# A change to a kernel

A Trainium2 kernel in Tile. Each change is traced through the code before it is run; then its result is given, and at the end why.

## The inputs

The reference program's inputs, by name, type and shape:

~~~text
L0_attn_x: float32 [8, 256, 128]
L0_attn_W_q: float32 [128, 128]
L0_attn_W_k: float32 [128, 128]
L0_attn_W_v: float32 [128, 128]
L0_ffn_Wr1: float32 [128, 64]
L0_ffn_br1: float32 [64]
L0_ffn_ln_scale: float32 [64]
L0_ffn_ln_bias: float32 [64]
L0_ffn_Wr2: float32 [64, 8]
L0_ffn_br2: float32 [8]
L0_ffn_W1: float32 [8, 128, 1024]
L0_ffn_b1: float32 [8, 1024]
L0_ffn_W2: float32 [8, 512, 128]
L0_ffn_b2: float32 [8, 128]
L1_attn_conv1_w: float32 [512, 1, 5]
L1_attn_conv1_b: float32 [512]
L1_attn_conv2_w: float32 [128, 4, 5]
L1_attn_conv2_b: float32 [128]
L1_attn_ln0_g: float32 [128]
L1_attn_ln0_b: float32 [128]
L1_attn_Wq: float32 [4, 128, 128]
L1_attn_bq: float32 [4, 128]
L1_attn_Wk: float32 [4, 128, 128]
L1_attn_bk: float32 [4, 128]
L1_attn_Wv: float32 [4, 128, 128]
L1_attn_bv: float32 [4, 128]
L1_attn_lnA_g: float32 [4, 128]
L1_attn_lnA_b: float32 [4, 128]
L1_attn_W1: float32 [128, 512]
L1_attn_b1: float32 [512]
L1_attn_W2: float32 [512, 128]
L1_attn_b2: float32 [128]
L1_attn_ln2_g: float32 [128]
L1_attn_ln2_b: float32 [128]
L1_ffn_w1_w: float32 [512, 128]
L1_ffn_w1_s: float32 [512]
L1_ffn_w2_w: float32 [512, 128]
L1_ffn_w2_s: float32 [512]
L1_ffn_h1_w: float32 [512, 512]
L1_ffn_h1_s: float32 [512]
L1_ffn_h2_w: float32 [512, 512]
L1_ffn_h2_s: float32 [512]
L1_ffn_w3_w: float32 [128, 512]
L1_ffn_w3_s: float32 [128]
~~~

## The kernel

This version passes the check below.

~~~python
from contextlib import ExitStack
import numpy as np
import concourse.bass as bass
import concourse.tile as tile
from concourse import mybir
from concourse._compat import with_exitstack
from concourse.masks import make_identity
F32 = mybir.dt.float32
I32 = mybir.dt.int32
AF = mybir.ActivationFunctionType
ALU = mybir.AluOpType
AX = mybir.AxisListType
PSUM = bass.MemoryType.PSUM
P = 128
B, N, D = 8, 256, 128
T = B * N
NB = 4
TB = T // NB
NT = TB // P
BB = TB // N
E, F = 8, 512
FC = F // P
R = 64
L, NH = 4, 16
HD = D // NH
J, KW = 4, 5
PADN = N + KW - 1
_COLS = [
    ("b1", E * 2 * FC), ("b2", E), ("conv1_w", J * KW), ("conv1_b", J), ("conv2_w", J * KW), ("conv2_b", 1),
    ("bq", L), ("fb1", FC), ("fb2", 1), ("w1_s", FC), ("w2_s", FC), ("h1_s", FC), ("h2_s", FC), ("w3_s", 1),
]
_ROWS = [
    ("br1", R), ("br2", E), ("ln0_g", D), ("ln0_b", D), ("lnA_g", L * D), ("lnA_b", L * D),
    ("bkv", L * 2 * D), ("ln2_g", D), ("ln2_b", D),
]
_TABS = [
    ("cosT", N), ("sinT", N), ("cos", N // P * D), ("ssin", N // P * D), ("rot", D), ("heads", D), ("head", NH), ("rev", E),
]
def _offsets(spec):
    at, found = 0, {}
    for name, n in spec:
        found[name] = (at, at + n)
        at += n
    return found, at
COLS, N_COLS = _offsets(_COLS)
ROWS, N_ROWS = _offsets(_ROWS)
TABS, N_TABS = _offsets(_TABS)
def _tables():
    inv = np.float32(1.0) / np.float32(10000.0) ** (np.arange(0, D, 2, dtype=np.float32) / np.float32(D))
    freqs = np.repeat(np.arange(N, dtype=np.float32)[:, None] * inv[None, :], 2, axis=-1).astype(np.float32)
    cos, sin = np.cos(freqs), np.sin(freqs)
    ssin = sin * np.where(np.arange(D) % 2 == 0, -1.0, 1.0).astype(np.float32)
    rot = np.zeros((D, D), np.float32)
    even = np.arange(0, D, 2)
    rot[even + 1, even] = -1.0
    rot[even, even + 1] = 1.0
    head = (np.arange(D)[:, None] // HD == np.arange(NH)[None, :]).astype(np.float32)
    heads = np.repeat(head, HD, axis=1) / np.float32(N)
    def by_token(a):
        return a.reshape(N // P, P, D).transpose(1, 0, 2).reshape(P, -1)
    parts = {
        "cosT": cos.T, "sinT": sin.T, "cos": by_token(cos), "ssin": by_token(ssin), "rot": rot, "heads": heads,
        "head": head, "rev": np.tile(np.arange(E, 0, -1, dtype=np.float32), (P, 1)),
    }
    tabs = np.concatenate([parts[n] for n, _ in _TABS], axis=1).astype(np.float32)
    sel = np.zeros((E, E, P), np.float32)
    sel[np.arange(E), np.arange(E), :] = 1.0
    return np.ascontiguousarray(tabs), sel
@with_exitstack
def tile_network(ctx: ExitStack, tc: tile.TileContext, a: dict, out: bass.AP):
    nc = tc.nc
    const = ctx.enter_context(tc.tile_pool(name="const", bufs=1))
    stream = ctx.enter_context(tc.tile_pool(name="stream", bufs=12))
    feat = ctx.enter_context(tc.tile_pool(name="feat", bufs=8))
    hidp = ctx.enter_context(tc.tile_pool(name="hid", bufs=3))
    tmpp = ctx.enter_context(tc.tile_pool(name="tmp", bufs=10))
    expp = ctx.enter_context(tc.tile_pool(name="experts", bufs=3))
    small = ctx.enter_context(tc.tile_pool(name="small", bufs=4))
    psp = ctx.enter_context(tc.tile_pool(name="ps", bufs=8, space=PSUM))
    def res():
        return stream.tile([P, NT, D], F32, tag="res", name="res")
    def featT():
        return feat.tile([P, TB], F32, tag="featT", name="featT")
    def hidden():
        return hidp.tile([P, J * BB * PADN], F32, tag="hid", name="hid")
    def tmp():
        return tmpp.tile([P, TB], F32, tag="tmp", name="tmp")
    def ps():
        return psp.tile([P, TB], F32, tag="ps", name="ps")
    def by_tile(ap, n=NT):
        return ap.rearrange("p (i d) -> p i d", i=n)
    def load(shape, src, tag, eng=None):
        t = const.tile(shape, F32, tag=tag, name=tag)
        (eng or nc.sync).dma_start(out=t, in_=src)
        return t
    ident = const.tile([P, P], F32, tag="ident", name="ident")
    make_identity(nc, ident)
    xs = []
    for blk in range(NB):
        x = res()
        nc.sync.dma_start(
            out=x, in_=a["x"][blk * TB : (blk + 1) * TB, :].rearrange("(i p) d -> p i d", p=P)
        )
        xs.append(x)
    wqkv = load([P, 3 * D], a["wqkv"], "wqkv", nc.gpsimd)
    wr1 = load([P, R], a["Wr1"], "wr1", nc.gpsimd)
    wr2 = load([R, E], a["Wr2"], "wr2", nc.gpsimd)
    lnr = load([R, 2], a["lnr"], "lnr", nc.gpsimd)
    cols = load([P, N_COLS], a["cols"], "cols", nc.gpsimd)
    rows = load([P, N_ROWS], a["rows"].partition_broadcast(P), "rows", nc.gpsimd)
    sel = load([E, E, P], a["sel"], "sel", nc.gpsimd)
    tabs = load([P, N_TABS], a["tabs"], "tabs", nc.gpsimd)
    experts = {}
    def load_expert(e):
        w1 = expp.tile([P, 2 * F], F32, tag="w1", name="w1")
        w2 = expp.tile([P, FC, D], F32, tag="w2", name="w2")
        nc.sync.dma_start(out=w1, in_=a["W1"][e])
        nc.sync.dma_start(out=w2, in_=a["W2"][e].rearrange("(c p) d -> p c d", p=P))
        experts[e] = (w1, w2)
    for e in range(2):
        load_expert(e)
    wq = load([P, L, D], a["Wq"].rearrange("l d c -> d l c"), "wq", nc.gpsimd)
    wkv = const.tile([P, L, 2, D], F32, tag="wkv", name="wkv")
    nc.gpsimd.dma_start(out=wkv[:, :, 0, :], in_=a["Wk"].rearrange("l d c -> d l c"))
    nc.gpsimd.dma_start(out=wkv[:, :, 1, :], in_=a["Wv"].rearrange("l d c -> d l c"))
    fw1 = load([P, F], a["fW1"], "fw1", nc.gpsimd)
    fw2 = load([P, FC, D], a["fW2"].rearrange("(c p) d -> p c d", p=P), "fw2", nc.gpsimd)
    g1 = load([P, F], a["w1T"], "g1", nc.gpsimd)
    g2 = load([P, F], a["w2T"], "g2", nc.gpsimd)
    gh1 = load([P, FC, F], a["h1T"].rearrange("(c p) o -> p c o", p=P), "gh1", nc.gpsimd)
    gh2 = load([P, FC, F], a["h2T"].rearrange("(c p) o -> p c o", p=P), "gh2", nc.gpsimd)
    g3 = load([P, FC, D], a["w3T"].rearrange("(c p) o -> p c o", p=P), "g3", nc.gpsimd)
    ones = const.tile([P, P], F32, tag="ones", name="ones")
    nc.gpsimd.memset(ones, 1.0 / N)
    def col(name, i=0):
        at = COLS[name][0] + i
        return cols[:, at : at + 1]
    def row(name, i=0, n=None):
        at, end = ROWS[name]
        n = n or end - at
        return rows[:, at + i * n : at + (i + 1) * n]
    def tab(name):
        return tabs[:, TABS[name][0] : TABS[name][1]]
    diag = const.tile([P, J * KW, P], F32, tag="diag", name="diag")
    for i in range(J * KW):
        nc.gpsimd.tensor_scalar_mul(diag[:, i, :], ident, col("conv1_w", i))
    def rsqrt(src, n, op, scalar):
        v = small.tile([P, n], F32, tag=f"rs_v{n}", name="rs_v")
        nc.vector.tensor_scalar(v, src, scalar, None, op)
        half = small.tile([P, n], I32, tag=f"rs_i{n}", name="rs_i")
        nc.vector.tensor_single_scalar(half, v.bitcast(I32), 1, ALU.logical_shift_right)
        y = small.tile([P, n], F32, tag=f"rs_y{n}", name="rs_y")
        nc.vector.tensor_scalar(y.bitcast(I32), half, -1.0, float(0x5F3759DF), ALU.mult, ALU.add)
        nc.vector.tensor_scalar(v, v, -0.5, None, ALU.mult)
        t = small.tile([P, n], F32, tag=f"rs_t{n}", name="rs_t")
        for _ in range(3):
            nc.vector.tensor_mul(t, y, v)
            nc.vector.tensor_mul(t, t, y)
            nc.vector.scalar_tensor_tensor(y, t, 1.5, y, ALU.add, ALU.mult)
        return y
    def layernorm(dst, src, eps, g=None, b=None):
        width = src.shape[-1]
        stats = small.tile([P, NT, 6], F32, tag="stats", name="stats")
        mv = small.tile([P, NT, 2], F32, tag="mv", name="mv")
        for i in range(NT):
            nc.vector.bn_stats(stats[:, i, :], src[:, i, :])
            nc.vector.bn_aggr(mv[:, i, :], stats[:, i, :])
        rstd = rsqrt(mv[:, :, 1], NT, ALU.add, eps)
        for i in range(NT):
            nc.vector.tensor_scalar(
                dst[:, i, :], src[:, i, :], mv[:, i, 0:1], rstd[:, i : i + 1], ALU.subtract, ALU.mult
            )
        if g is not None:
            shape = [P, NT, width]
            nc.vector.tensor_mul(dst, dst, g.unsqueeze(1).to_broadcast(shape))
            nc.gpsimd.tensor_add(dst, dst, b.unsqueeze(1).to_broadcast(shape))
    def transposed(src):
        p = ps()
        for i in range(NT):
            nc.tensor.transpose(p[:, i * P : (i + 1) * P], src[:, i, :], ident)
        return p
    def to_feat(src):
        p = transposed(src)
        t = featT()
        nc.scalar.copy(t, p)
        return t
    def to_tokens(srcT):
        p = ps()
        for i in range(NT):
            nc.tensor.transpose(p[:, i * P : (i + 1) * P], srcT[:, i * P : (i + 1) * P], ident)
        return by_tile(p)
    def dense(w, src, n_in=1):
        p = ps()
        for c in range(n_in):
            nc.tensor.matmul(p, lhsT=w(c), rhs=src(c), start=(c == 0), stop=(c == n_in - 1))
        return p
    def attention0(x):
        xT = to_feat(x)
        qkv = hidden()[:, : NT * 3 * D].rearrange("p (i s d) -> p i s d", i=NT, s=3)
        sums = small.tile([P, NT, 2], F32, tag="sums", name="sums")
        for i in range(NT):
            p = ps()
            nc.tensor.matmul(p[:, : 3 * D], lhsT=xT[:, i * P : (i + 1) * P], rhs=wqkv, start=True, stop=True)
            nc.scalar.copy(qkv[:, i].rearrange("p s d -> p (s d)"), p[:, : 3 * D])
        sq = hidden()[:, : NT * 2 * D].rearrange("p (i s d) -> p i s d", i=NT, s=2)
        for i in range(NT):
            nc.vector.tensor_mul(sq[:, i], qkv[:, i, 0:2, :], qkv[:, i, 0:2, :])
        nc.vector.tensor_reduce(sums, sq, AX.X, ALU.add)
        rn = rsqrt(sums.rearrange("p i s -> p (i s)"), 2 * NT, ALU.max, 1e-24)
        kv = by_tile(tmp())
        for i in range(NT):
            nc.vector.scalar_tensor_tensor(
                kv[:, i, :], qkv[:, i, 1, :], rn[:, 2 * i + 1 : 2 * i + 2], qkv[:, i, 2, :], ALU.mult, ALU.mult
            )
        feats = ps()
        tiles = NT // BB
        for b in range(BB):
            for i in range(tiles):
                nc.tensor.matmul(
                    feats[:, b * D : (b + 1) * D], lhsT=ones, rhs=kv[:, b * tiles + i, :],
                    start=(i == 0), stop=(i == tiles - 1),
                )
        s = by_tile(tmp())
        for i in range(NT):
            b = i // tiles
            nc.vector.scalar_tensor_tensor(
                s[:, i, :], qkv[:, i, 0, :], rn[:, 2 * i : 2 * i + 1], feats[:, b * D : (b + 1) * D], ALU.mult, ALU.mult
            )
        nc.vector.tensor_add(s, s, x)
        y = res()
        layernorm(y, s, 1e-5)
        return y
    xs = [attention0(x) for x in xs]
    logits = const.tile([P, NB * NT, E], F32, tag="logits", name="logits")
    xTs = [to_feat(x) for x in xs]
    def router(blk):
        p = ps()[:, : NT * R].rearrange("p (i r) -> p i r", i=NT)
        for i in range(NT):
            nc.tensor.matmul(p[:, i, :], lhsT=xTs[blk][:, i * P : (i + 1) * P], rhs=wr1, start=True, stop=True)
        h = tmp()[:, : NT * R].rearrange("p (i r) -> p i r", i=NT)
        nc.vector.tensor_add(h, p, row("br1").unsqueeze(1).to_broadcast([P, NT, R]))
        hn = tmp()[:, : NT * R].rearrange("p (i r) -> p i r", i=NT)
        layernorm(hn, h, 1e-6)
        pT = ps()
        for i in range(NT):
            nc.tensor.transpose(pT[:R, i * P : (i + 1) * P], hn[:, i, :], ident)
        hT = tmp()
        nc.scalar.activation(hT[:R, :], pT[:R, :], AF.Gelu_apprx_tanh, bias=lnr[:, 1:2], scale=lnr[:, 0:1])
        pl = ps()[:, : NT * E].rearrange("p (i e) -> p i e", i=NT)
        for i in range(NT):
            nc.tensor.matmul(pl[:, i, :], lhsT=hT[:R, i * P : (i + 1) * P], rhs=wr2, start=True, stop=True)
        nc.vector.tensor_add(
            logits[:, blk * NT : (blk + 1) * NT, :], pl, row("br2").unsqueeze(1).to_broadcast([P, NT, E])
        )
    for blk in range(NB):
        router(blk)
    NTT = NB * NT
    wide = [P, NTT, E]
    def every(name):
        return const.tile(wide, F32, tag=name, name=name)
    def each(name):
        return const.tile([P, NTT], F32, tag=name, name=name)
    def spread(v):
        return v.unsqueeze(2).to_broadcast(wide)
    probs, key, top1, top2, rest = every("probs"), every("key"), every("top1"), every("top2"), every("rest")
    m0, m1, m2, km, den = each("m0"), each("m1"), each("m2"), each("km"), each("den")
    rev = tab("rev").unsqueeze(1).to_broadcast(wide)
    nc.vector.tensor_reduce(m0, logits, AX.X, ALU.max)
    nc.vector.tensor_sub(probs, logits, spread(m0))
    nc.scalar.activation(probs, probs, AF.Exp)
    nc.vector.tensor_reduce(den, probs, AX.X, ALU.add)
    nc.vector.reciprocal(den, den)
    nc.vector.tensor_mul(probs, probs, spread(den))
    def top(dst, best, src):
        nc.vector.tensor_reduce(best, src, AX.X, ALU.max)
        nc.vector.tensor_tensor(key, src, spread(best), ALU.is_equal)
        nc.vector.tensor_mul(key, key, rev)
        nc.vector.tensor_reduce(km, key, AX.X, ALU.max)
        nc.vector.tensor_tensor(dst, key, spread(km), ALU.is_equal)
    top(top1, m1, probs)
    nc.vector.scalar_tensor_tensor(rest, top1, -2.0, probs, ALU.mult, ALU.add)
    top(top2, m2, rest)
    nc.vector.tensor_add(den, m1, m2)
    nc.vector.reciprocal(den, den)
    nc.vector.tensor_mul(m1, m1, den)
    nc.vector.tensor_mul(m2, m2, den)
    nc.vector.tensor_mul(top1, top1, spread(m1))
    nc.vector.tensor_mul(top2, top2, spread(m2))
    nc.vector.tensor_add(top1, top1, top2)
    maskT = const.tile([E, NB, TB], F32, tag="maskT", name="maskT")
    for blk in range(NB):
        p = ps()
        for i in range(NT):
            nc.tensor.transpose(p[:E, i * P : (i + 1) * P], top1[:, blk * NT + i, :], ident)
        nc.vector.tensor_copy(maskT[:, blk, :], p[:E, :])
    accs = [const.tile([P, TB], F32, tag=f"acc{blk}", name=f"acc{blk}") for blk in range(NB)]
    def expert_in(e, blk):
        w1, _ = experts[e]
        g = hidden()[:, : FC * TB].rearrange("p (c t) -> p c t", c=FC)
        for c in range(FC):
            p2 = dense(lambda _: w1[:, F + c * P : F + (c + 1) * P], lambda _: xTs[blk])
            p1 = dense(lambda _: w1[:, c * P : (c + 1) * P], lambda _: xTs[blk])
            gl = tmp()
            nc.scalar.activation(gl, p2, AF.Gelu_apprx_tanh, bias=col("b1", e * 2 * FC + FC + c))
            nc.vector.scalar_tensor_tensor(g[:, c, :], p1, col("b1", e * 2 * FC + c), gl, ALU.add, ALU.mult)
        return g
    def expert_out(e, blk, g):
        _, w2 = experts[e]
        mp = dense(lambda _: sel[:, e, :], lambda _: maskT[:, blk, :])
        m = tmp()
        nc.scalar.copy(m, mp)
        y = dense(lambda c: w2[:, c, :], lambda c: g[:, c, :], FC)
        if e == 0:
            nc.vector.scalar_tensor_tensor(accs[blk], y, col("b2", e), m, ALU.add, ALU.mult)
        else:
            ym = tmp()
            nc.vector.scalar_tensor_tensor(ym, y, col("b2", e), m, ALU.add, ALU.mult)
            nc.vector.tensor_add(accs[blk], accs[blk], ym)
    pending = None
    for e in range(E):
        if e + 2 < E:
            load_expert(e + 2)
        for blk in range(NB):
            g = expert_in(e, blk)
            if pending is not None:
                expert_out(*pending)
            pending = (e, blk, g)
    expert_out(*pending)
    def finish_experts(blk):
        s = by_tile(tmp())
        nc.vector.tensor_add(s, to_tokens(accs[blk]), xs[blk])
        y = res()
        layernorm(y, s, 1e-5)
        return y
    xs = [finish_experts(blk) for blk in range(NB)]
    def conv(x):
        xp = tmpp.tile([P, BB, PADN], F32, tag="xp", name="xp", bufs=2)
        h1 = hidden().rearrange("p (j b n) -> p j b n", j=J, b=BB)
        for t in (xp, h1):
            nc.gpsimd.memset(t[..., 0:2], 0.0)
            nc.gpsimd.memset(t[..., N + 2 : N + 4], 0.0)
        nc.scalar.copy(xp[:, :, 2 : N + 2], transposed(x).rearrange("p (b n) -> p b n", b=BB))
        for j in range(J):
            p = ps()
            for k in range(KW):
                nc.tensor.matmul(
                    p, lhsT=diag[:, j * KW + k, :], rhs=xp[:, :, k : k + N], start=(k == 0), stop=(k == KW - 1)
                )
            nc.scalar.activation(
                h1[:, j, :, 2 : N + 2], p.rearrange("p (b n) -> p b n", b=BB), AF.Gelu, bias=col("conv1_b", j)
            )
        acc = tmp()
        ab = acc.rearrange("p (b n) -> p b n", b=BB)
        for j in range(J):
            for k in range(KW):
                src, w = h1[:, j, :, k : k + N], col("conv2_w", j * KW + k)
                if j == k == 0:
                    nc.vector.tensor_scalar(ab, src, w, col("conv2_b"), ALU.mult, ALU.add)
                else:
                    nc.vector.scalar_tensor_tensor(ab, src, w, ab, ALU.mult, ALU.add)
        s = by_tile(tmp())
        nc.vector.tensor_add(s, to_tokens(acc), x)
        h = res()
        layernorm(h, s, 1e-12, row("ln0_g"), row("ln0_b"))
        return h
    hs = [conv(x) for x in xs]
    tiles = NT // BB
    per_batch = [P, BB, N]
    def linear_attention(l, h):
        hT = to_feat(h)
        q = tmp()
        nc.scalar.activation(q, dense(lambda _: wq[:, l, :], lambda _: hT), AF.Gelu, bias=col("bq", l))
        nc.gpsimd.tensor_scalar_add(q, q, 0.21)
        qr = tmp()
        qs = tmp()
        cosT = tab("cosT").unsqueeze(1).to_broadcast(per_batch)
        sinT = tab("sinT").unsqueeze(1).to_broadcast(per_batch)
        nc.gpsimd.tensor_mul(qr.rearrange("p (b n) -> p b n", b=BB), q.rearrange("p (b n) -> p b n", b=BB), cosT)
        nc.vector.tensor_mul(
            qs.rearrange("p (b n) -> p b n", b=BB),
            dense(lambda _: tab("rot"), lambda _: q).rearrange("p (b n) -> p b n", b=BB),
            sinT,
        )
        nc.vector.tensor_add(qr, qr, qs)
        kv = hidden()[:, : NT * 2 * D].rearrange("p (i s d) -> p i s d", i=NT, s=2)
        bkv = row("bkv", l, 2 * D).unsqueeze(1).to_broadcast([P, 2, 2 * D])
        for i in range(0, NT, 2):
            p = ps()
            for n in range(2):
                nc.tensor.matmul(
                    p[:, n * 2 * D : (n + 1) * 2 * D], lhsT=hT[:, (i + n) * P : (i + n + 1) * P],
                    rhs=wkv[:, l].rearrange("p s d -> p (s d)"), start=True, stop=True,
                )
            nc.vector.tensor_add(
                kv[:, i : i + 2].rearrange("p i s d -> p i (s d)"), p.rearrange("p (i c) -> p i c", i=2), bkv
            )
        k = tmp()
        nc.scalar.activation(by_tile(k), kv[:, :, 0, :], AF.Gelu)
        kr, ks = tmp(), tmp()
        kb = k.rearrange("p (b n) -> p b n", b=BB)
        cos = tab("cos").unsqueeze(1).to_broadcast(per_batch)
        nc.vector.scalar_tensor_tensor(kr.rearrange("p (b n) -> p b n", b=BB), kb, 0.21, cos, ALU.add, ALU.mult)
        pairs = k.rearrange("p (b n two) -> p b n two", b=BB, two=2)
        outs = ks.rearrange("p (b n two) -> p b n two", b=BB, two=2)
        ssin = tab("ssin").rearrange("p (n two) -> p n two", two=2)
        for side in range(2):
            nc.vector.scalar_tensor_tensor(
                outs[:, :, :, side], pairs[:, :, :, 1 - side], 0.21,
                ssin[:, :, side].unsqueeze(1).to_broadcast([P, BB, N // 2]), ALU.add, ALU.mult,
            )
        nc.gpsimd.tensor_add(kr, kr, ks)
        pm, pkv = ps(), ps()
        for b in range(BB):
            for i in range(tiles):
                t = b * tiles + i
                nc.tensor.matmul(
                    pm[:, b : b + 1], lhsT=k[:, t * P : (t + 1) * P], rhs=ones[:, 0:1],
                    start=(i == 0), stop=(i == tiles - 1),
                )
        for b in range(BB):
            for i in range(tiles):
                t = b * tiles + i
                nc.tensor.matmul(
                    pkv[:, b * D : (b + 1) * D], lhsT=kr[:, t * P : (t + 1) * P], rhs=kv[:, t, 1, :],
                    start=(i == 0), stop=(i == tiles - 1),
                )
        mean = small.tile([P, BB], F32, tag="mean", name="mean")
        nc.vector.tensor_scalar_add(mean, pm[:, :BB], 0.21)
        means = small.tile([P, BB, NH], F32, tag="means", name="means")
        for b in range(BB):
            nc.vector.tensor_scalar_mul(means[:, b, :], tab("head"), mean[:, b : b + 1])
        kvh = tmpp.tile([P, BB, D], F32, tag="kvh", name="kvh", bufs=3)
        nc.vector.tensor_mul(
            kvh, pkv[:, : BB * D].rearrange("p (b d) -> p b d", b=BB),
            tab("heads").unsqueeze(1).to_broadcast([P, BB, D]),
        )
        po, pd = ps(), ps()
        for i in range(NT):
            nc.tensor.matmul(
                pd[:, i * NH : (i + 1) * NH], lhsT=q[:, i * P : (i + 1) * P], rhs=means[:, i // tiles, :],
                start=True, stop=True,
            )
        for i in range(NT):
            nc.tensor.matmul(
                po[:, i * P : (i + 1) * P], lhsT=qr[:, i * P : (i + 1) * P], rhs=kvh[:, i // tiles, :],
                start=True, stop=True,
            )
        z = small.tile([P, NT * NH], F32, tag="z", name="z")
        nc.vector.tensor_scalar_add(z, pd[:, : NT * NH], 1e-6)
        nc.vector.reciprocal(z, z)
        s = tmp()
        nc.vector.tensor_mul(
            s.rearrange("p (h d) -> p h d", d=HD), po.rearrange("p (h d) -> p h d", d=HD),
            z.unsqueeze(2).to_broadcast([P, NT * NH, HD]),
        )
        s = by_tile(s)
        nc.vector.tensor_add(s, s, h)
        y = res()
        layernorm(y, s, 1e-12, row("lnA_g", l, D), row("lnA_b", l, D))
        return y
    for l in range(L):
        hs = [linear_attention(l, h) for h in hs]
    def ffn(h, x):
        hT = to_feat(h)
        f = hidden()[:, : FC * TB].rearrange("p (c t) -> p c t", c=FC)
        for c in range(FC):
            p = dense(lambda _: fw1[:, c * P : (c + 1) * P], lambda _: hT)
            nc.scalar.activation(f[:, c, :], p, AF.Gelu, bias=col("fb1", c))
        p = dense(lambda c: fw2[:, c, :], lambda c: f[:, c, :], FC)
        o = tmp()
        nc.scalar.activation(o, p, AF.Identity, bias=col("fb2"))
        s = by_tile(tmp())
        nc.vector.tensor_add(s, to_tokens(o), h)
        n = by_tile(tmp())
        layernorm(n, s, 1e-12, row("ln2_g"), row("ln2_b"))
        nc.vector.tensor_add(n, n, x)
        y = res()
        layernorm(y, n, 1e-5)
        return y
    xs = [ffn(h, x) for h, x in zip(hs, xs)]
    def gated(x):
        xT = to_feat(x)
        h = hidden()[:, : FC * TB].rearrange("p (c t) -> p c t", c=FC)
        for c in range(FC):
            p1 = dense(lambda _: g1[:, c * P : (c + 1) * P], lambda _: xT)
            p2 = dense(lambda _: g2[:, c * P : (c + 1) * P], lambda _: xT)
            t = tmp()
            nc.scalar.activation(t, p1, AF.Silu, scale=col("w1_s", c))
            nc.vector.scalar_tensor_tensor(h[:, c, :], p2, col("w2_s", c), t, ALU.mult, ALU.mult)
        return h
    def deeper(h, w, scale):
        o = hidden()[:, : FC * TB].rearrange("p (c t) -> p c t", c=FC)
        for c in range(FC):
            p = dense(lambda i: w[:, i, c * P : (c + 1) * P], lambda i: h[:, i, :], FC)
            nc.scalar.activation(o[:, c, :], p, AF.Gelu, scale=col(scale, c))
        return o
    for blk in range(NB):
        h = gated(xs[blk])
        h = deeper(h, gh1, "h1_s")
        h = deeper(h, gh2, "h2_s")
        o = tmp()
        nc.scalar.activation(o, dense(lambda c: g3[:, c, :], lambda c: h[:, c, :], FC), AF.Copy, scale=col("w3_s"))
        s = by_tile(tmp())
        nc.vector.tensor_add(s, to_tokens(o), xs[blk])
        y = res()
        layernorm(y, s, 1e-5)
        nc.sync.dma_start(
            out=out[blk * TB : (blk + 1) * TB, :].rearrange("(i p) d -> p i d", p=P), in_=y
        )
def _laid_out(v):
    def by_col(x):
        return x.reshape(-1, P).T
    cols = {
        "b1": by_col(v["L0_ffn_b1"]), "b2": by_col(v["L0_ffn_b2"]),
        "conv1_w": v["L1_attn_conv1_w"].reshape(P, J * KW), "conv1_b": v["L1_attn_conv1_b"].reshape(P, J),
        "conv2_w": v["L1_attn_conv2_w"].reshape(P, J * KW), "conv2_b": v["L1_attn_conv2_b"].reshape(P, 1),
        "bq": by_col(v["L1_attn_bq"]), "fb1": by_col(v["L1_attn_b1"]), "fb2": by_col(v["L1_attn_b2"]),
        "w1_s": by_col(v["L1_ffn_w1_s"]), "w2_s": by_col(v["L1_ffn_w2_s"]), "h1_s": by_col(v["L1_ffn_h1_s"]),
        "h2_s": by_col(v["L1_ffn_h2_s"]), "w3_s": by_col(v["L1_ffn_w3_s"]),
    }
    rows = {
        "br1": v["L0_ffn_br1"], "br2": v["L0_ffn_br2"], "ln0_g": v["L1_attn_ln0_g"], "ln0_b": v["L1_attn_ln0_b"],
        "lnA_g": v["L1_attn_lnA_g"], "lnA_b": v["L1_attn_lnA_b"],
        "bkv": np.concatenate([v["L1_attn_bk"], v["L1_attn_bv"]], axis=1),
        "ln2_g": v["L1_attn_ln2_g"], "ln2_b": v["L1_attn_ln2_b"],
    }
    tabs, sel = _tables()
    return {
        "x": v["L0_attn_x"].reshape(T, D),
        "wqkv": np.concatenate([v["L0_attn_W_q"].T, v["L0_attn_W_k"].T, v["L0_attn_W_v"].T], axis=1),
        "Wr1": v["L0_ffn_Wr1"], "Wr2": v["L0_ffn_Wr2"],
        "lnr": np.stack([v["L0_ffn_ln_scale"], v["L0_ffn_ln_bias"]], axis=1),
        "cols": np.concatenate([cols[n] for n, _ in _COLS], axis=1),
        "rows": np.concatenate([rows[n].reshape(-1) for n, _ in _ROWS]),
        "sel": sel, "tabs": tabs,
        "W1": v["L0_ffn_W1"], "W2": v["L0_ffn_W2"],
        "Wq": v["L1_attn_Wq"], "Wk": v["L1_attn_Wk"], "Wv": v["L1_attn_Wv"],
        "fW1": v["L1_attn_W1"], "fW2": v["L1_attn_W2"],
        "w1T": v["L1_ffn_w1_w"].T, "w2T": v["L1_ffn_w2_w"].T, "h1T": v["L1_ffn_h1_w"].T,
        "h2T": v["L1_ffn_h2_w"].T, "w3T": v["L1_ffn_w3_w"].T,
    }
def kernel(**inputs):
    import concourse.bacc as _bacc
    from concourse.bass_utils import run_bass_kernel_spmd as _run
    nc = _bacc.Bacc("TRN2", target_bir_lowering=False, num_devices=1)
    arrays, aps = {}, {}
    for name, x in _laid_out({n: np.asarray(x) for n, x in inputs.items()}).items():
        x = np.ascontiguousarray(x)
        arrays[f"in_{name}_dram"] = x
        aps[name] = nc.dram_tensor(f"in_{name}_dram", x.shape, mybir.dt.from_np(x.dtype), kind="ExternalInput").ap()
    out = nc.dram_tensor("out_0_dram", (T, D), F32, kind="ExternalOutput").ap()
    with tile.TileContext(nc) as tc:
        tile_network(tc, aps, out)
    r = _run(nc, [arrays], core_ids=[0])
    return r.results[0]["out_0_dram"].reshape(B, N, D)
~~~

## The check

Each version is built for the chip and then run in the instruction-level simulator with its race detector on. The run must end, and the outputs must be finite and agree with the reference within bounds. A version can fail by a data race, a semaphore race, a deadlock, NaN or inf, wrong values, a read of memory that it has not written, or a refusal by the build. The simulator fills memory that was never written with NaN and refuses most reads of bytes that still belong to an earlier tile. Tile gives a tile its slot at its first write; tiles of one tag take their slots in the order in which the code first writes them, while other ready work may be reordered; a deadlock over slots is found when the kernel is built. The race detector takes semaphore waits and drains, with what follows from them, as order. Queue order serves between TensorE's matmuls and transposes, except in the row-tile case below; on another engine it does not order a compute instruction's write after an earlier compute instruction's read, whatever the distance. It also counts as data races, when nothing orders them, two engines on one PSUM bank and 32-partition quadrant, reads included; two matmuls from different row tiles of one tiling mode into one bank and quadrant; and two Pool instructions in which different Q7 cores both read or both write the same 16 partitions, the cores being counted from each operand's start partition. A wait on an engine's compute instruction covers its earlier compute instructions. Most reads of SBUF or PSUM bytes last written under another tensor's name are refused, padding included.

## Change 1, to the kernel above

~~~diff
--- before.py
+++ after.py
@@ -72,11 +72,13 @@
     const = ctx.enter_context(tc.tile_pool(name="const", bufs=1))
     stream = ctx.enter_context(tc.tile_pool(name="stream", bufs=12))
     feat = ctx.enter_context(tc.tile_pool(name="feat", bufs=8))
-    hidp = ctx.enter_context(tc.tile_pool(name="hid", bufs=3))
-    tmpp = ctx.enter_context(tc.tile_pool(name="tmp", bufs=10))
-    expp = ctx.enter_context(tc.tile_pool(name="experts", bufs=3))
-    small = ctx.enter_context(tc.tile_pool(name="small", bufs=4))
+    hidp = ctx.enter_context(tc.tile_pool(name="hid", bufs=4))
+    small = ctx.enter_context(tc.tile_pool(name="small", bufs=6))
     psp = ctx.enter_context(tc.tile_pool(name="ps", bufs=8, space=PSUM))
+    first = ctx.enter_context(ExitStack())
+    once = first.enter_context(tc.tile_pool(name="once", bufs=1))
+    expp = first.enter_context(tc.tile_pool(name="experts", bufs=2))
+    tmpp = first.enter_context(tc.tile_pool(name="tmp", bufs=10))
     def res():
         return stream.tile([P, NT, D], F32, tag="res", name="res")
     def featT():
@@ -89,10 +91,21 @@
         return psp.tile([P, TB], F32, tag="ps", name="ps")
     def by_tile(ap, n=NT):
         return ap.rearrange("p (i d) -> p i d", i=n)
-    def load(shape, src, tag, eng=None):
-        t = const.tile(shape, F32, tag=tag, name=tag)
-        (eng or nc.sync).dma_start(out=t, in_=src)
+    def load(shape, src, tag, pool=const):
+        t = pool.tile(shape, F32, tag=tag, name=tag)
+        nc.gpsimd.dma_start(out=t, in_=src)
         return t
+    def interleaved(chains):
+        chains = list(chains)
+        results, going = [None] * len(chains), list(range(len(chains)))
+        while going:
+            for i in list(going):
+                try:
+                    next(chains[i])
+                except StopIteration as end:
+                    results[i] = end.value
+                    going.remove(i)
+        return results
     ident = const.tile([P, P], F32, tag="ident", name="ident")
     make_identity(nc, ident)
     xs = []
@@ -102,14 +115,14 @@
             out=x, in_=a["x"][blk * TB : (blk + 1) * TB, :].rearrange("(i p) d -> p i d", p=P)
         )
         xs.append(x)
-    wqkv = load([P, 3 * D], a["wqkv"], "wqkv", nc.gpsimd)
-    wr1 = load([P, R], a["Wr1"], "wr1", nc.gpsimd)
-    wr2 = load([R, E], a["Wr2"], "wr2", nc.gpsimd)
-    lnr = load([R, 2], a["lnr"], "lnr", nc.gpsimd)
-    cols = load([P, N_COLS], a["cols"], "cols", nc.gpsimd)
-    rows = load([P, N_ROWS], a["rows"].partition_broadcast(P), "rows", nc.gpsimd)
-    sel = load([E, E, P], a["sel"], "sel", nc.gpsimd)
-    tabs = load([P, N_TABS], a["tabs"], "tabs", nc.gpsimd)
+    wqkv = load([P, 3 * D], a["wqkv"], "wqkv", once)
+    wr1 = load([P, R], a["Wr1"], "wr1", once)
+    wr2 = load([R, E], a["Wr2"], "wr2", once)
+    lnr = load([R, 2], a["lnr"], "lnr", once)
+    cols = load([P, N_COLS], a["cols"], "cols")
+    rows = load([P, N_ROWS], a["rows"].partition_broadcast(P), "rows")
+    sel = load([E, E, P], a["sel"], "sel", once)
+    tabs = load([P, N_TABS], a["tabs"], "tabs")
     experts = {}
     def load_expert(e):
         w1 = expp.tile([P, 2 * F], F32, tag="w1", name="w1")
@@ -119,17 +132,17 @@
         experts[e] = (w1, w2)
     for e in range(2):
         load_expert(e)
-    wq = load([P, L, D], a["Wq"].rearrange("l d c -> d l c"), "wq", nc.gpsimd)
+    wq = load([P, L, D], a["Wq"].rearrange("l d c -> d l c"), "wq")
     wkv = const.tile([P, L, 2, D], F32, tag="wkv", name="wkv")
     nc.gpsimd.dma_start(out=wkv[:, :, 0, :], in_=a["Wk"].rearrange("l d c -> d l c"))
     nc.gpsimd.dma_start(out=wkv[:, :, 1, :], in_=a["Wv"].rearrange("l d c -> d l c"))
-    fw1 = load([P, F], a["fW1"], "fw1", nc.gpsimd)
-    fw2 = load([P, FC, D], a["fW2"].rearrange("(c p) d -> p c d", p=P), "fw2", nc.gpsimd)
-    g1 = load([P, F], a["w1T"], "g1", nc.gpsimd)
-    g2 = load([P, F], a["w2T"], "g2", nc.gpsimd)
-    gh1 = load([P, FC, F], a["h1T"].rearrange("(c p) o -> p c o", p=P), "gh1", nc.gpsimd)
-    gh2 = load([P, FC, F], a["h2T"].rearrange("(c p) o -> p c o", p=P), "gh2", nc.gpsimd)
-    g3 = load([P, FC, D], a["w3T"].rearrange("(c p) o -> p c o", p=P), "g3", nc.gpsimd)
+    fw1 = load([P, F], a["fW1"], "fw1")
+    fw2 = load([P, FC, D], a["fW2"].rearrange("(c p) d -> p c d", p=P), "fw2")
+    g1 = load([P, F], a["w1T"], "g1")
+    g2 = load([P, F], a["w2T"], "g2")
+    gh1 = load([P, FC, F], a["h1T"].rearrange("(c p) o -> p c o", p=P), "gh1")
+    gh2 = load([P, FC, F], a["h2T"].rearrange("(c p) o -> p c o", p=P), "gh2")
+    g3 = load([P, FC, D], a["w3T"].rearrange("(c p) o -> p c o", p=P), "g3")
     ones = const.tile([P, P], F32, tag="ones", name="ones")
     nc.gpsimd.memset(ones, 1.0 / N)
     def col(name, i=0):
@@ -196,17 +209,20 @@
         return p
     def attention0(x):
         xT = to_feat(x)
+        yield
         qkv = hidden()[:, : NT * 3 * D].rearrange("p (i s d) -> p i s d", i=NT, s=3)
         sums = small.tile([P, NT, 2], F32, tag="sums", name="sums")
         for i in range(NT):
             p = ps()
             nc.tensor.matmul(p[:, : 3 * D], lhsT=xT[:, i * P : (i + 1) * P], rhs=wqkv, start=True, stop=True)
             nc.scalar.copy(qkv[:, i].rearrange("p s d -> p (s d)"), p[:, : 3 * D])
+        yield
         sq = hidden()[:, : NT * 2 * D].rearrange("p (i s d) -> p i s d", i=NT, s=2)
         for i in range(NT):
             nc.vector.tensor_mul(sq[:, i], qkv[:, i, 0:2, :], qkv[:, i, 0:2, :])
         nc.vector.tensor_reduce(sums, sq, AX.X, ALU.add)
         rn = rsqrt(sums.rearrange("p i s -> p (i s)"), 2 * NT, ALU.max, 1e-24)
+        yield
         kv = by_tile(tmp())
         for i in range(NT):
             nc.vector.scalar_tensor_tensor(
@@ -220,6 +236,7 @@
                     feats[:, b * D : (b + 1) * D], lhsT=ones, rhs=kv[:, b * tiles + i, :],
                     start=(i == 0), stop=(i == tiles - 1),
                 )
+        yield
         s = by_tile(tmp())
         for i in range(NT):
             b = i // tiles
@@ -230,8 +247,8 @@
         y = res()
         layernorm(y, s, 1e-5)
         return y
-    xs = [attention0(x) for x in xs]
-    logits = const.tile([P, NB * NT, E], F32, tag="logits", name="logits")
+    xs = interleaved(attention0(x) for x in xs)
+    logits = once.tile([P, NB * NT, E], F32, tag="logits", name="logits")
     xTs = [to_feat(x) for x in xs]
     def router(blk):
         p = ps()[:, : NT * R].rearrange("p (i r) -> p i r", i=NT)
@@ -239,27 +256,29 @@
             nc.tensor.matmul(p[:, i, :], lhsT=xTs[blk][:, i * P : (i + 1) * P], rhs=wr1, start=True, stop=True)
         h = tmp()[:, : NT * R].rearrange("p (i r) -> p i r", i=NT)
         nc.vector.tensor_add(h, p, row("br1").unsqueeze(1).to_broadcast([P, NT, R]))
+        yield
         hn = tmp()[:, : NT * R].rearrange("p (i r) -> p i r", i=NT)
         layernorm(hn, h, 1e-6)
+        yield
         pT = ps()
         for i in range(NT):
             nc.tensor.transpose(pT[:R, i * P : (i + 1) * P], hn[:, i, :], ident)
         hT = tmp()
         nc.scalar.activation(hT[:R, :], pT[:R, :], AF.Gelu_apprx_tanh, bias=lnr[:, 1:2], scale=lnr[:, 0:1])
+        yield
         pl = ps()[:, : NT * E].rearrange("p (i e) -> p i e", i=NT)
         for i in range(NT):
             nc.tensor.matmul(pl[:, i, :], lhsT=hT[:R, i * P : (i + 1) * P], rhs=wr2, start=True, stop=True)
         nc.vector.tensor_add(
             logits[:, blk * NT : (blk + 1) * NT, :], pl, row("br2").unsqueeze(1).to_broadcast([P, NT, E])
         )
-    for blk in range(NB):
-        router(blk)
+    interleaved(router(blk) for blk in range(NB))
     NTT = NB * NT
     wide = [P, NTT, E]
     def every(name):
-        return const.tile(wide, F32, tag=name, name=name)
+        return once.tile(wide, F32, tag=name, name=name)
     def each(name):
-        return const.tile([P, NTT], F32, tag=name, name=name)
+        return once.tile([P, NTT], F32, tag=name, name=name)
     def spread(v):
         return v.unsqueeze(2).to_broadcast(wide)
     probs, key, top1, top2, rest = every("probs"), every("key"), every("top1"), every("top2"), every("rest")
@@ -287,13 +306,7 @@
     nc.vector.tensor_mul(top1, top1, spread(m1))
     nc.vector.tensor_mul(top2, top2, spread(m2))
     nc.vector.tensor_add(top1, top1, top2)
-    maskT = const.tile([E, NB, TB], F32, tag="maskT", name="maskT")
-    for blk in range(NB):
-        p = ps()
-        for i in range(NT):
-            nc.tensor.transpose(p[:E, i * P : (i + 1) * P], top1[:, blk * NT + i, :], ident)
-        nc.vector.tensor_copy(maskT[:, blk, :], p[:E, :])
-    accs = [const.tile([P, TB], F32, tag=f"acc{blk}", name=f"acc{blk}") for blk in range(NB)]
+    accs = [once.tile([P, TB], F32, tag=f"acc{blk}", name=f"acc{blk}") for blk in range(NB)]
     def expert_in(e, blk):
         w1, _ = experts[e]
         g = hidden()[:, : FC * TB].rearrange("p (c t) -> p c t", c=FC)
@@ -316,23 +329,35 @@
             ym = tmp()
             nc.vector.scalar_tensor_tensor(ym, y, col("b2", e), m, ALU.add, ALU.mult)
             nc.vector.tensor_add(accs[blk], accs[blk], ym)
-    pending = None
+    maskT = once.tile([E, NB, TB], F32, tag="maskT", name="maskT")
+    def transpose_mask(blk):
+        p = ps()
+        for i in range(NT):
+            nc.tensor.transpose(p[:E, i * P : (i + 1) * P], top1[:, blk * NT + i, :], ident)
+        nc.vector.tensor_copy(maskT[:, blk, :], p[:E, :])
+    pending = []
     for e in range(E):
-        if e + 2 < E:
-            load_expert(e + 2)
+        if e > 0 and e + 1 < E:
+            load_expert(e + 1)
         for blk in range(NB):
-            g = expert_in(e, blk)
-            if pending is not None:
-                expert_out(*pending)
-            pending = (e, blk, g)
-    expert_out(*pending)
+            pending.append((e, blk, expert_in(e, blk)))
+            if len(pending) > 2:
+                done = pending.pop(0)
+                if done[0] == 0:
+                    transpose_mask(done[1])
+                expert_out(*done)
+    for step in pending:
+        expert_out(*step)
     def finish_experts(blk):
         s = by_tile(tmp())
         nc.vector.tensor_add(s, to_tokens(accs[blk]), xs[blk])
+        yield
         y = res()
         layernorm(y, s, 1e-5)
         return y
-    xs = [finish_experts(blk) for blk in range(NB)]
+    xs = interleaved(finish_experts(blk) for blk in range(NB))
+    first.close()
+    tmpp = ctx.enter_context(tc.tile_pool(name="tmp1", bufs=28))
     def conv(x):
         xp = tmpp.tile([P, BB, PADN], F32, tag="xp", name="xp", bufs=2)
         h1 = hidden().rearrange("p (j b n) -> p j b n", j=J, b=BB)
@@ -349,6 +374,7 @@
             nc.scalar.activation(
                 h1[:, j, :, 2 : N + 2], p.rearrange("p (b n) -> p b n", b=BB), AF.Gelu, bias=col("conv1_b", j)
             )
+            yield
         acc = tmp()
         ab = acc.rearrange("p (b n) -> p b n", b=BB)
         for j in range(J):
@@ -358,30 +384,21 @@
                     nc.vector.tensor_scalar(ab, src, w, col("conv2_b"), ALU.mult, ALU.add)
                 else:
                     nc.vector.scalar_tensor_tensor(ab, src, w, ab, ALU.mult, ALU.add)
+            yield
         s = by_tile(tmp())
         nc.vector.tensor_add(s, to_tokens(acc), x)
         h = res()
         layernorm(h, s, 1e-12, row("ln0_g"), row("ln0_b"))
         return h
-    hs = [conv(x) for x in xs]
+    hs = interleaved(conv(x) for x in xs)
     tiles = NT // BB
     per_batch = [P, BB, N]
     def linear_attention(l, h):
         hT = to_feat(h)
+        yield
         q = tmp()
         nc.scalar.activation(q, dense(lambda _: wq[:, l, :], lambda _: hT), AF.Gelu, bias=col("bq", l))
         nc.gpsimd.tensor_scalar_add(q, q, 0.21)
-        qr = tmp()
-        qs = tmp()
-        cosT = tab("cosT").unsqueeze(1).to_broadcast(per_batch)
-        sinT = tab("sinT").unsqueeze(1).to_broadcast(per_batch)
-        nc.gpsimd.tensor_mul(qr.rearrange("p (b n) -> p b n", b=BB), q.rearrange("p (b n) -> p b n", b=BB), cosT)
-        nc.vector.tensor_mul(
-            qs.rearrange("p (b n) -> p b n", b=BB),
-            dense(lambda _: tab("rot"), lambda _: q).rearrange("p (b n) -> p b n", b=BB),
-            sinT,
-        )
-        nc.vector.tensor_add(qr, qr, qs)
         kv = hidden()[:, : NT * 2 * D].rearrange("p (i s d) -> p i s d", i=NT, s=2)
         bkv = row("bkv", l, 2 * D).unsqueeze(1).to_broadcast([P, 2, 2 * D])
         for i in range(0, NT, 2):
@@ -394,6 +411,18 @@
             nc.vector.tensor_add(
                 kv[:, i : i + 2].rearrange("p i s d -> p i (s d)"), p.rearrange("p (i c) -> p i c", i=2), bkv
             )
+        yield
+        qr, qs = tmp(), tmp()
+        cosT = tab("cosT").unsqueeze(1).to_broadcast(per_batch)
+        sinT = tab("sinT").unsqueeze(1).to_broadcast(per_batch)
+        nc.gpsimd.tensor_mul(qr.rearrange("p (b n) -> p b n", b=BB), q.rearrange("p (b n) -> p b n", b=BB), cosT)
+        nc.vector.tensor_mul(
+            qs.rearrange("p (b n) -> p b n", b=BB),
+            dense(lambda _: tab("rot"), lambda _: q).rearrange("p (b n) -> p b n", b=BB),
+            sinT,
+        )
+        nc.vector.tensor_add(qr, qr, qs)
+        yield
         k = tmp()
         nc.scalar.activation(by_tile(k), kv[:, :, 0, :], AF.Gelu)
         kr, ks = tmp(), tmp()
@@ -409,6 +438,7 @@
                 ssin[:, :, side].unsqueeze(1).to_broadcast([P, BB, N // 2]), ALU.add, ALU.mult,
             )
         nc.gpsimd.tensor_add(kr, kr, ks)
+        yield
         pm, pkv = ps(), ps()
         for b in range(BB):
             for i in range(tiles):
@@ -434,6 +464,7 @@
             kvh, pkv[:, : BB * D].rearrange("p (b d) -> p b d", b=BB),
             tab("heads").unsqueeze(1).to_broadcast([P, BB, D]),
         )
+        yield
         po, pd = ps(), ps()
         for i in range(NT):
             nc.tensor.matmul(
@@ -445,6 +476,7 @@
                 po[:, i * P : (i + 1) * P], lhsT=qr[:, i * P : (i + 1) * P], rhs=kvh[:, i // tiles, :],
                 start=True, stop=True,
             )
+        yield
         z = small.tile([P, NT * NH], F32, tag="z", name="z")
         nc.vector.tensor_scalar_add(z, pd[:, : NT * NH], 1e-6)
         nc.vector.reciprocal(z, z)
@@ -455,29 +487,33 @@
         )
         s = by_tile(s)
         nc.vector.tensor_add(s, s, h)
+        yield
         y = res()
         layernorm(y, s, 1e-12, row("lnA_g", l, D), row("lnA_b", l, D))
         return y
     for l in range(L):
-        hs = [linear_attention(l, h) for h in hs]
+        hs = interleaved(linear_attention(l, h) for h in hs)
     def ffn(h, x):
         hT = to_feat(h)
         f = hidden()[:, : FC * TB].rearrange("p (c t) -> p c t", c=FC)
         for c in range(FC):
             p = dense(lambda _: fw1[:, c * P : (c + 1) * P], lambda _: hT)
             nc.scalar.activation(f[:, c, :], p, AF.Gelu, bias=col("fb1", c))
+        yield
         p = dense(lambda c: fw2[:, c, :], lambda c: f[:, c, :], FC)
         o = tmp()
         nc.scalar.activation(o, p, AF.Identity, bias=col("fb2"))
         s = by_tile(tmp())
         nc.vector.tensor_add(s, to_tokens(o), h)
+        yield
         n = by_tile(tmp())
         layernorm(n, s, 1e-12, row("ln2_g"), row("ln2_b"))
         nc.vector.tensor_add(n, n, x)
+        yield
         y = res()
         layernorm(y, n, 1e-5)
         return y
-    xs = [ffn(h, x) for h, x in zip(hs, xs)]
+    xs = interleaved(ffn(h, x) for h, x in zip(hs, xs))
     def gated(x):
         xT = to_feat(x)
         h = hidden()[:, : FC * TB].rearrange("p (c t) -> p c t", c=FC)
~~~

### Trace

1. Hunks in order.
- Pools: `hid` 3→4, `small` 4→6, `experts` 3→2; `once` (bufs=1), `experts` and `tmp` (10) move into the stack `first`.
- `load` takes a pool and always issues on gpsimd; `interleaved` advances generators round-robin, one segment each.
- `wqkv`, `wr1`, `wr2`, `lnr`, `sel` go to `once`; other weights stay in `const`.
- `attention0`: four yields, four chains interleaved; tags featT, hid, ps, tmp, sums, rs_*8.
- `logits`, `every`, `each`, `accs`, `maskT` go to `once`; `router` interleaved with three yields.
- Mask transposes move into the expert loop; prefetch becomes `e + 1`; `pending` is two deep.
- `finish_experts` interleaved; `first.close()`; `tmpp` rebound to `tmp1` with 28 slots.
- `conv` yields inside both `j` loops; tags xp (bufs=2), hid, ps, tmp.
- `linear_attention`: the qr/qs block moves after kv; seven yields; tag kvh (bufs=3).
- `ffn` interleaved with three yields.

2. SBUF space per partition. A tmp, res or featT slot is 512×4 = 2048 B. A hid slot is J·BB·PADN = 4·2·260 = 2080 floats = 8320 B.
- `const`: ident 512, cols 138×4 = 552, rows 2120×4 = 8480, tabs 1304×4 = 5216, wq 2048, wkv 4096, fw1, fw2, g1, g2, g3 5×2048 = 10240, gh1 and gh2 16384, ones 512, diag 10240. The sum is 58280 B.
- stream 24576, feat 16384, hid 33280, small a few KiB at 6 slots of small tags.
- The lasting total is about 132.5 KB plus small.
- First phase: once about 26.5 KB (sel 4096, maskT 8192, accs 8192, wqkv 1536, six wide tiles 3072, the rest small), experts 2×6144 = 12288, tmp 20480. The total is near 192 KB plus small.
- Second phase: tmp1 28×2048 = 57344, xp 2×2080, kvh 3×1024. The total is near 197 KB plus small.

The Trainium skill, "SBUF — State Buffer", gives about 208 KiB usable, 212992 B. With small below about 8 KB both phases fit with more than 5 KiB to spare.

3. The hid tag in `attention0`, 4 slots. The trace order under `interleaved` is:
- Round 1: `to_feat` for chains 0..3, four featT slots of 8.
- Round 2: each chain writes `qkv` with `nc.scalar.copy(qkv[:, i]...)`. qkv0, qkv1, qkv2, qkv3 are hid tiles 1 to 4.
- Round 3: chain 0 takes `sq = hidden()...` and first writes it with `nc.vector.tensor_mul(sq[:, i], qkv[:, i, 0:2, :], qkv[:, i, 0:2, :])`. sq0 is hid tile 5.

Tiles of one tag are first written in the order the code writes them, so qkv0..3 all hold slots before sq0 is written. All four slots are then taken.

4. Can any qkv be released before a sq is written? The last readers of a chain's `qkv` are:
- round 4: `scalar_tensor_tensor(kv[:, i, :], qkv[:, i, 1, :], rn[:, 2 * i + 1 : 2 * i + 2], qkv[:, i, 2, :], ...)`
- round 5: `scalar_tensor_tensor(s[:, i, :], qkv[:, i, 0, :], rn[:, 2 * i : 2 * i + 1], feats[...], ...)`

Both read `rn`. It comes from `rsqrt(sums...)`, `sums` from `tensor_reduce(sums, sq, ...)`, and `sq` needs a hid slot. So qkv_c is freed only after sq_c is written, for c = 0, 1, 2 and 3. sq0 needs one of four slots, each held by a qkv whose release needs its own sq, and sq1..sq3 come after sq0 in tag order. Reordering other ready work frees nothing, since no other hid tile is live. In the passing version the order was qkv0, sq0, qkv1, sq1, at most two live per chain against 3 slots. The new order needs 5 slots and has 4. This is a cycle over slots, certain on every schedule.

5. `router`. Tags: h0..3 (round 1), hn0..3 (round 2), hT0..3 (round 3), 12 tiles against 10 slots. h_c's last read is in `layernorm(hn, h, 1e-6)` in round 2, so h0 is free before hT2, the eleventh tile. No cycle arises here.

6. Expert loop. `g` tiles: after the append `pending` holds 3, then one is drained, so three are live against 4 hid slots.
- e=0: blk 2 pops (0,0), blk 3 pops (0,1).
- e=1: `load_expert(2)` needs expert 0's slots (bufs=2). w1 of expert 0 is free after `expert_in(0, 3)`. w2 of expert 0 is free after `expert_out(0, 3)`, popped at e=1, blk 1, which needs only experts 0 and 1.
- The w2 load of expert 2 waits for that, and expert 2 is first used at e=2. The wait resolves.
- e=7: no load; the tail drains (7,2) and (7,3).

`maskT[:, blk, :]` is written by `transpose_mask(done[1])` just ahead of `expert_out(0, blk)` for blk 0..3, each before its first read. `accs[blk]` is first written under `if e == 0`.

7. `first.close()` and `tmp1`. `tmp()` looks up `tmpp` at call time, so later calls use `tmp1`. After the close the code reads `ident`, `cols`, `rows`, `tabs`, `ones`, `diag` and weights in `const`, and `xs` in `stream`. No `once` name is read in `conv` or later.

8. `conv`. xp has 2 slots, and round 1 writes xp0..xp3. xp2 needs xp0 released, which needs chain 0's matmuls for j = 1..3, traced later. Those write fresh ps tiles. In ps tag order chain 2's `transposed(x)` tile precedes chain 0's j=1 tile, and it is drained by `nc.scalar.copy(xp[...])`, which needs xp2. Chain 2's j=0 `p` also precedes it in tag order, and its first write reads `xp[:, :, k : k + N]` of xp2. So chain 0's j=1 `p` waits for chain 2's j=0 `p`, which waits for xp2, which waits for chain 0's j=3 matmuls. This is a second slot cycle.

9. `linear_attention`. kvh has 3 slots for four chains. kvh3 needs kvh0 released by the `po` matmuls of chain 0 in the next round. In ps order pm3 and pkv3 can be written without kvh3; pkv3 stays live, leaving banks for pd0 and po0. That resolves. hid holds four kv tiles in 4 slots. tmp peaks at q, qr, qs, k, kr, ks, s = 7×4 = 28 slots. `ffn` holds four `f` tiles in 4 hid slots, each released without a further hid tile.

10. Weighing. Space fits, the operands are unchanged, and each moved name is written before it is read. Two slot cycles stand: hid in `attention0` (steps 3 and 4), met first and certain, and xp with ps in `conv` (step 8). The build should find the cycle at the first write of sq0 and report a deadlock before any simulation.

Verdict before the run: it deadlocks (chance of passing: 3 in 100).

### Result

The version deadlocked.

~~~text
DeadlockException: Deadlock detected!
Tile w1_953 (needed by I-955, InstDMACopy from kernel.py::130) is waiting for a slot of tag 'w1' (without tag= or offset=, a tile's tag is its name) of pool 'experts' (bufs=2); all of that tag's slots are held by w1_111, w1_115.
Tile w2_954 (needed by I-956, InstDMACopy from kernel.py::131) is waiting for a slot of tag 'w2' (without tag= or offset=, a tile's tag is its name) of pool 'experts' (bufs=2); all of that tag's slots are held by w2_112, w2_116.
Tile hid_245 (needed by I-246, InstTensorTensor from kernel.py::222) is waiting for a slot of tag 'hid' (without tag= or offset=, a tile's tag is its name) of pool 'hid' (bufs=4); all of that tag's slots are held by hid_189, hid_203, hid_217, hid_231.
If the tiles on a line above must be live at the same time, raise bufs= for their tag or give some of them another tag.
  line 588, in kernel: with tile.TileContext(nc) as tc:
~~~

## Trying a fix

Steps 3 and 4 found it: hid_245 is sq0, and hid_189, hid_203, hid_217 and hid_231 are the four qkv tiles holding bufs=4. The w1_953 and w2_954 lines only follow. A repair must free sq from `hid`; step 8's xp cycle needs four slots.

~~~diff
--- before.py
+++ after.py
@@ -218,5 +218,5 @@
             nc.scalar.copy(qkv[:, i].rearrange("p s d -> p (s d)"), p[:, : 3 * D])
         yield
-        sq = hidden()[:, : NT * 2 * D].rearrange("p (i s d) -> p i s d", i=NT, s=2)
+        sq = once.tile([P, NT, 2, D], F32, tag="sq", name="sq")
         for i in range(NT):
             nc.vector.tensor_mul(sq[:, i], qkv[:, i, 0:2, :], qkv[:, i, 0:2, :])
@@ -360,5 +360,5 @@
     tmpp = ctx.enter_context(tc.tile_pool(name="tmp1", bufs=28))
     def conv(x):
-        xp = tmpp.tile([P, BB, PADN], F32, tag="xp", name="xp", bufs=2)
+        xp = tmpp.tile([P, BB, PADN], F32, tag="xp", name="xp", bufs=4)
         h1 = hidden().rearrange("p (j b n) -> p j b n", j=J, b=BB)
         for t in (xp, h1):
~~~

Each sq is freed by its own tensor_reduce, so one slot serves four chains while four qkv tiles keep `hid`. Four xp slots remove the wait on later ps tiles. The costs are 4096 B in the first phase and 4160 B in the second, whose total becomes about 208300 B of about 212,800 B. The three kvh slots still resolve as step 9 says. The remaining risk is the space total, or a race that the deadlock hid. Chance of passing: 85 in 100.

The patched version passed the check.

The run confirms that `sq` outside `hid` and four `xp` slots together pass, with `kvh` at bufs=3; it was not run on a chip. The patch cures the fault and keeps the interleaving, but with one `sq` slot each chain's squares wait for the previous `tensor_reduce`. "must free sq from `hid`" is false: a fifth `hid` slot also breaks that cycle, if space is found elsewhere. The `xp` hunk was not tested alone.

## Why change 1 failed

The rule comes from the check's statement on slots: a tile takes its slot at its first write, in code order per tag. A tag therefore needs a further slot when every holder's last read depends on a later tile of that tag. Before the change the chains ran in sequence, so `attention0` needed two of three `hid` slots, and in code order each `conv` chain's last read of its `xp` came before the next chain's first write of its own.

On a chip. The build stops while the instructions are being ordered, so no program exists and nothing reaches a chip.

The trace in hindsight. Steps 3 and 4 decided it, by the right cause.

Step 2 has false counts. "cols 138×4 = 552" should be 143×4 = 572, and "rows 2120×4 = 8480" should be 2632×4 = 10528. "The sum is 58280 B" becomes 60348 B, the lasting total 134588 B and the second phase 199164 B plus small, which still fits. Its size for `small` was an estimate, never summed. "once about 26.5 KB" is also off: the tiles of `once` sum to 25704 B before padding, and the first phase to 193060 B plus small, which fits as well.

Step 6 stands: the patched version keeps `experts` at bufs=2. Step 8's `xp` cycle follows from tag order, but the message does not list it; alone it was not run. Step 9's claim that three `kvh` slots suffice is borne out by the patched version, which keeps bufs=3. Its "tmp peaks at ... 28 slots" is false as a peak: 28 is the number of `tmp` tiles that one layer takes, and `qs`, `k`, `kr` and `ks` have their last reads before `s` is written.

To carry over. When sequential per-block code is interleaved round-robin, list each tag's first writes in the new order and count the tiles live at each yield. If every chain writes such a tile in one round, and its last reader depends on a tile of the same tag that is first written in a later round, that tag needs more slots than there are chains.
